# A change to a kernel

A Trainium2 kernel in raw Bass. Each change is traced through the code before it is run; then its result is given, and at the end why.

## The inputs

From the reference program:

~~~python
kernel_name = 'mk_vit_tower_d1_tok_img768_r4_be7ed4'
~~~

The reference program's inputs, by name, type and shape:

~~~text
x: float32 [64, 224, 224, 3]
L0_tok_W: float32 [768, 192]
L0_tok_b: float32 [192]
L0_attn_Wq: float32 [192, 192]
L0_attn_Wk: float32 [192, 192]
L0_attn_Wv: float32 [192, 192]
L0_attn_Wproj: float32 [192, 192]
L0_ffn_Wr: float32 [192, 8]
L0_ffn_w1: float32 [8, 192, 768]
L0_ffn_w3: float32 [8, 192, 768]
L0_ffn_w2: float32 [8, 768, 192]
L0_ffn_s1: float32 [192, 768]
L0_ffn_s3: float32 [192, 768]
L0_ffn_s2: float32 [768, 192]
~~~

## The kernel

This version passes the check below. Parts that the changes do not touch are left out, as marked.

~~~python
from contextlib import ExitStack
import numpy as np
import concourse.bass as bass
from concourse import mybir
ALU = mybir.AluOpType
ACT = mybir.ActivationFunctionType
AX = mybir.AxisListType
F32 = mybir.dt.float32
F16 = mybir.dt.float16
U32 = mybir.dt.uint32
I32 = mybir.dt.int32
B, GRID, PATCH = 64, 14, 16
S = GRID * GRID
N = B * S
D, NH, HD = 192, 12, 16
DP = PATCH * PATCH * 3
KP = DP // 128
TP = S // 2
UT = 4 * TP
UNITS = N // UT
PER = N // 128
E, INNER = 8, 768
MI = INNER // 128
CAP = -(-N * 2 * 5 // (E * 4))
SLOTS = E * CAP
EU = CAP // UT
KD = D // 2
# ... lines 28 to 31 left out
QK_SCALE = 2.0 ** 5
QW = 64
# ... lines 34 to 38 left out
FAR = S - NEAR
HELD = 64
# ... lines 41 to 49 left out
class Tally:
    def __init__(self):
        self.base, self.n = 0, 0
    def step(self, ins, sem):
        self.n += 1
        ins.then_inc(sem, 1)
# ... lines 56 to 64 left out
LN1T, QK, VV, YT, PROJ, X2T, ROUTE, TOK = (
# ... lines 66 to 79 left out
NB = 2
PAIRS = 2 * NH // 2
LAG = 4
ST = 512
SHARED = -(-N // ST)
TAIL = N - (SHARED - 1) * ST
XT = 128
XR = CAP // 8 - 3 * XT
XU = 3 * XT + XR
XUNITS = E * CAP // XU
XR16 = -(-XR // 16) * 16
SPARE = 3 * XT + XR16
def fills(kind, u, pos):
    def jobs(kind, before=99):
        return sum(1 for p in TURNS[kind] if p % NB == pos % NB and p < before)
    count = sum(jobs(k) for k in KINDS[:KINDS.index(kind)]) + jobs(kind, pos) + 1
    if kind == "mid":
        return count + (u - 1) * jobs("mid")
    return count + ((MIDS - 1) * jobs("mid") if KINDS.index(kind) > KINDS.index("mid") else 0)
# ... lines 99 to 103 left out
    return (kind in ("first", "mid", "late", "last"), kind in ("pro", "first", "mid", "late"),
            kind in ("mid", "late", "last", "end"), kind in ("pre", "pro", "first", "mid"))
# ... lines 106 to 128 left out
def over(ap, shape):
    while ap.ndim < len(shape):
        ap = ap.unsqueeze(1)
    return ap.to_broadcast(shape)
# ... lines 133 to 145 left out
    if kind in ("pro", "first"):
        return 1
    return prior + 2 if ahead else prior + 2 - slot
def attention(nc, dram):
    with ExitStack() as ctx:
        def sb(name, shape, dt=F32):
            return ctx.enter_context(nc.sbuf_tensor(name, shape, dt))
        def sem(name):
            return ctx.enter_context(nc.semaphore(name))
        def ps(name):
            return ctx.enter_context(nc.psum_tensor(name, [128, 512], F32))
# ... lines 157 to 159 left out
        w_qkv = sb("w_qkv", [KD, 2 * 3 * D])
        w_proj = sb("w_proj", [KD, 2 * D])
        w_route = sb("w_route", [128, 2 * E])
        rope = sb("rope", [128, 2 * 2 * (HD // 2)])
        ident = sb("ident", [128, 128])
        causal = sb("causal", [128, MASKED])
        zeros = sb("zeros", [128, SPARE * D // 128])
        h_new = [sb(f"h_new{s}", [128, 4, D]) for s in range(2)]
        h = [sb(f"h{s}", [128, 4, D]) for s in range(2)]
# ... lines 169 to 176 stand in the diff
        v = [sb(f"v{s}", [128, 4, NH, VW]) for s in range(2)]
        v_held = [sb(f"v_held{s}", [128, 2, 2, NH * VW]) for s in range(2)]
        x_pair = sb("x_pair", [128, 4, 2, PACKED])
        weights = sb("weights", [128, 4, 2, PACKED])
        x_product = sb("x_product", [128, 2, PACKED])
        recip = sb("recip", [128, 2, PACKED])
        den = sb("den", [128, 2, 2 * NH])
        y = sb("y", [128, 4, NH, HD])
        y_t = sb("y_t", [KD, 2 * UT + PAD])
# ... lines 186 to 194 left out
        bank = [ps(f"bank{b}") for b in range(NB)]
        score = [ctx.enter_context(nc.psum_tensor(f"score{b}", [128, 2, 512], F32)) for b in range(2)]
        y_sum = [ps(f"y_sum{b}") for b in range(2)]
        consts_in, zeroed, zero_set = sem("consts_in"), sem("zeroed"), sem("zero_set")
        patches_in = [sem(f"patches_in{s}") for s in range(2)]
        full = [sem(f"bank_full{b}") for b in range(NB)]
        free = [sem(f"bank_free{b}") for b in range(NB)]
        names = ("normed_ready roped scored copied_out gelued crossed multiplied_x inverted weighted floored attended "
                 "y_ready qk_rotated qk_hi spread_ready rstd_ready x2_ready vector_steps presets spacer biased h_kept x2t_spacer")
        (normed_ready, roped, scored, copied_out, gelued, crossed, multiplied_x, inverted, weighted, floored, attended,
         y_ready, qk_rotated, qk_hi, spread_ready, rstd_ready, x2_ready, vec, presets, spacer, biased, h_kept, x2t_spacer) = (
             map(sem, names.split()))
        rows_out = [sem(f"rows_out{s}") for s in range(2)]
        x2t_out = [sem(f"x2t_out{s}") for s in range(2)]
        logits_out = [sem(f"logits_out{s}") for s in range(2)]
        qk_turned = [[sem(f"qk_turned{i}{s}") for s in range(2)] for i in range(2)]
        held_in = [sem(f"held_in{s}") for s in range(2)]
# ... lines 212 to 215 left out
        def _(sp):
            for s in range(2):
                sp.dma_start(patches[s][:, 0:KP * UT], dram["patches"][s * 128:(s + 1) * 128, :]).then_inc(patches_in[s], 16)
            for dst, src in constants:
                sp.dma_start(dst[:], dram[src]).then_inc(consts_in, 16)
            def turn(kind, u, prior, slot):
                prev = 1 - slot
                pairs, has_next, has_prev, has_tokens = parts_of(kind)
# ... lines 224 to 228 left out
                if has_next:
# ... lines 230 to 232 left out
                    for pos in VV:
                        sp.wait_ge(free[pos % NB], fills(kind, u, pos))
                        sp.sem_inc(x2t_spacer, 1)
                    for b in range(2):
                        held = v_held[prev][HELD * b:HELD * b + HELD, :, b, :]
                        part = v[prev][0:HELD].rearrange("p (i b) h d -> p i b (h d)", b=2)[:, :, b, :]
                        sp.dma_start(held, part).then_inc(held_in[prev], 16)
# ... lines 240 to 259 left out
                if has_prev:
                    for pos in X2T:
                        sp.wait_ge(free[pos % NB], fills(kind, u, pos))
# ... lines 263 to 266 left out
                    sp.wait_ge(free[pos % NB], fills(kind, u, pos))
                    sp.sem_inc(x2t_spacer, 1)
                    sp.dma_start(dram["logits"][:, bass.ds((u - 1) * UT, UT)], logits[prev][:]).then_inc(logits_out[prev], 16)
# ... lines 270 to 275 left out
        def _(act):
# ... lines 277 to 280 left out
            act.dma_start(dram["table"].rearrange("(v s) c -> v (s c)", s=XU), dram["empty_table"]).then_inc(zeroed, 16)
            def turn(kind, u, prior, slot):
                prev = 1 - slot
                pairs, has_next, has_prev, has_tokens = parts_of(kind)
                def copy_out(pos, dst, rows, cols=UT):
                    act.wait_ge(full[pos % NB], fills(kind, u, pos))
                    nc.scalar.copy(dst, bank[pos % NB][0:rows, 0:cols]).then_inc(free[pos % NB], 1)
                def copy_scores(u, n, opens):
                    pair = PAIRS * u + n
                    act.wait_ge(scored, pair + 1)
                    if not opens:
                        act.wait_ge(weighted, pair - 3)
                    nc.scalar.activation(x_pair[:, n % 4], score[n % 2][:, :, 0:PACKED], ACT.Copy,
                                         scale=QK_SCALE ** -2).then_inc(copied_out, 1)
                for n in range(PAIRS):
                    if pairs and n < PAIRS - 1:
# ... lines 297 to 302 stand in the diff
                        if kind != "first" or n >= 4:
# ... lines 304 to 312 stand in the diff
                    if n in (3, 4) and has_next:
                        for t in range(2 * n - 6, 2 * n - 4):
                            copy_out(QK[t], qk_raw[:, t, :], 128, 2 * D)
                    if n in (4, 5) and has_next:
# ... lines 317 to 319 left out
                        act.wait_ge(full[pos % NB], fills(kind, u, pos))
# ... lines 321 to 324 left out
                        last.then_inc(free[pos % NB], 1)
# ... lines 326 to 328 left out
                    if n in (6, 7) and has_next:
                        if kind != "pro":
                            act.wait_ge(qk_turned[n - 6][slot], 32 * turned_uses(kind, u, prior, slot, False))
                        for t in range(2 * n - 12, 2 * n - 10):
                            act.wait_ge(qk_rotated, 4 * u + 5 + t)
                            for a, parts in ((0, slice(0, 3, 2)), (1, slice(0, 2))):
                                src = rotated[:, t, a * NH:(a + 1) * NH, :].unsqueeze(2).to_broadcast([128, NH, 2, HD])
                                nc.scalar.copy(heads_of(qk[:, t], a)[:, :, parts, :], src).then_inc(qk_hi, 1)
# ... lines 337 to 351 left out
        def _(dve):
            chain = Tally()
            def step(ins):
                chain.step(ins, vec)
            def settle():
                dve.wait_ge(vec, chain.value)
# ... lines 358 to 362 left out
            for s in range(2):
                nc.vector.memset(v[s][:], 1.0).then_inc(presets, 1)
                nc.vector.memset(v_held[s][:], 0.0).then_inc(presets, 1)
                nc.vector.memset(patches[s][:, KP * UT:KP * UT + PAD], 0.0).then_inc(presets, 1)
# ... lines 367 to 377 left out
            tables = rope[:].rearrange("p (a c f) -> p a c f", a=2, c=2)
# ... lines 379 to 389 left out
            def norm(which, nth, src, dst, ready):
                dve.wait_ge(rstd_ready, nth)
                for t in range(4):
                    nc.vector.tensor_scalar(dst[:, t, :], src[:, t, :], moments[:, which, t, 0:1],
                                            rstd[:, which, t:t + 1], ALU.subtract, ALU.mult).then_inc(ready, 1)
            def multiply_x(u, n):
                dve.wait_ge(copied_out, PAIRS * u + n + 1)
                nc.vector.scalar_tensor_tensor(x_product[:, n % 2], x_pair[:, n % 4, 0], SCORE_SCALE / 2,
                                               x_pair[:, n % 4, 1], ALU.mult, ALU.mult).then_inc(multiplied_x, 1)
            def weigh(u, n):
                dve.wait_ge(crossed, PAIRS * u + n + 1)
                dve.wait_ge(inverted, PAIRS * u + n + 1)
                nc.vector.tensor_tensor(weights[:, n % 4], weights[:, n % 4], over(recip[:, n % 2], [128, 2, PACKED]),
                                        ALU.mult).then_inc(weighted, 1)
            def floor(u, n):
                dve.wait_ge(weighted, PAIRS * u + n + 1)
                masked = weights[:, n % 4, :, 0:MASKED]
                nc.vector.scalar_tensor_tensor(masked, masked, FLOOR, over(causal[:], [128, 2, MASKED]),
                                               ALU.max, ALU.mult).then_inc(floored, 1)
            def outputs(u, image):
# ... lines 410 to 416 left out
                nc.vector.tensor_tensor(out, sums[:, :, 0:HD], den[:, 1, :].unsqueeze(2).to_broadcast([128, 2 * NH, HD]),
                                        ALU.mult).then_inc(y_ready, 1)
            def turn(kind, u, prior, slot):
                prev = 1 - slot
                pairs, has_next, has_prev, has_tokens = parts_of(kind)
                def out_of(jobs):
                    for pos in jobs[-NB:]:
                        dve.wait_ge(free[pos % NB], fills(kind, u, pos))
                for n in range(PAIRS):
                    if pairs:
                        pair = PAIRS * u + n
                        if n < PAIRS - 1:
                            if kind != "first" or n >= 1:
                                dve.wait_ge(inverted, pair)
                            multiply_x(u, n + 1)
                        elif has_next:
                            dve.wait_ge(inverted, pair)
# ... lines 434 to 438 left out
                    if pairs:
                        dve.wait_ge(multiplied_x, pair + 1)
                        if kind != "first" or n >= 2:
                            dve.wait_ge(weighted, pair - 1)
# ... lines 443 to 445 left out
                    if n == 0 and has_prev:
                        floor(u - 1, PAIRS - 1)
                    if n == 0 and has_next:
                        norm(0, token_root(u - 1), h_new[prev], normed, normed_ready)
# ... lines 450 to 471 stand in the diff
                        for t in range(2 * n - 12, 2 * n - 10):
                            dve.wait_ge(qk_hi, 8 * u + 8 + 2 * t + 2)
                            lo = qk[:, t, :, HD:HD + NH * QW].rearrange("p a (h x) -> p a h x", h=NH)[:, :, :, 0:HD]
                            hi = qk[:, t].rearrange("p a x -> p (a x)")[:, 0:2 * NH * QW]\
                                .rearrange("p (a h x) -> p a h x", a=2, h=NH)[:, :, :, 0:HD]
                            src = rotated[:, t].rearrange("p (a h) d -> p a h d", a=2)
                            nc.vector.tensor_tensor(lo, src, hi, ALU.subtract).then_inc(roped, 1)
                    if n == 5 and has_prev:
                        dve.wait_ge(rows_out[prev], 64 * prior + 64)
                        dve.wait_ge(h_kept, u)
                        for k, pos in enumerate(PROJ):
                            dve.wait_ge(full[pos % NB], fills(kind, u, pos))
                            new, old = (x[prev][:, 2 * k:2 * k + 2, :].rearrange("p t d -> p (t d)") for x in (h2, h))
                            nc.vector.tensor_tensor(new, bank[pos % NB][:, 0:2 * D], old, ALU.add)\
                              .then_inc(free[pos % NB], 1)
# ... lines 487 to 492 left out
                    if n == 11 and has_tokens:
                        dve.wait_ge(free[TOK[-1] % NB], fills(kind, u, TOK[-1]))
# ... lines 495 to 502 left out
        def _(pool):
# ... lines 504 to 516 left out
            def turn(kind, u, prior, slot):
                pairs, has_next, has_prev, has_tokens = parts_of(kind)
# ... lines 519 to 527 left out
        def _(pe):
# ... lines 529 to 534 left out
            def turn(kind, u, prior, slot):
                prev = 1 - slot
                pairs, has_next, has_prev, has_tokens = parts_of(kind)
# ... lines 538 to 643 left out
            def attend(kind, u, n, v, held):
# ... lines 645 to 649 left out
                for c, head in enumerate((at, at + 1)):
# ... lines 651 to 653 left out
                    far = v[0:FAR, 2 * image + 1].rearrange("p h d -> p (h d)")
# ... lines 655 to 663 left out
class RouteTensors:
    def __init__(self, ctx, nc):
        def sb(name, shape, dt=F32):
            return ctx.enter_context(nc.sbuf_tensor(name, shape, dt))
# ... lines 668 to 670 left out
        self.top, self.norm, self.best, self.w1, self.w2 = (
            sb(n, [128, PER]) for n in ("top", "norm", "best", "w1", "w2"))
        self.before = sb("before", [128, 128])
# ... lines 674 to 685 left out
        self.total, self.offset = (ctx.enter_context(nc.psum_tensor(n, [128, 512], F32)) for n in ("total", "offset"))
        (self.logits_in, self.bits_in, self.consts_in, self.entry_in, self.shifted, self.powered, self.vec, self.keyed,
         self.keys_out, self.keys_in, self.compared, self.totalled, self.settled, self.level_out, self.levels_in,
         self.enlarged, self.ranked, self.summed, self.placed, self.spacer) = (
            ctx.enter_context(nc.semaphore(n)) for n in (
# ... lines 691 to 698 left out
class RouteSteps:
    def __init__(self, nc, dve, R):
        self.nc, self.dve, self.R = nc, dve, R
    def step(self, ins):
        self.R.chain.step(ins, self.R.vec)
        self.dve.wait_ge(self.R.vec, self.R.chain.value)
# ... lines 705 to 717 left out
def choices(nc, dram, slot_of, entry, T, R):
    with nc.Block() as block:
# ... lines 720 to 738 left out
        def _(pool):
            n = 0
            pool.wait_ge(T.weights_hi, 3)
            for raw, hi, lo, last in lower_parts(T, 0):
                nc.gpsimd.tensor_scalar(raw, raw, WEIGHT_SCALE, None, ALU.mult).then_inc(R.enlarged, 1)
                pool.wait_ge(R.enlarged, n + 1)
                ins = nc.gpsimd.tensor_tensor(lo, raw, hi, ALU.subtract).then_inc(R.enlarged, 1)
# ... lines 746 to 750 left out
        def _(dve):
            S = RouteSteps(nc, dve, R)
            step, tt, ts, fold = S.step, S.tt, S.ts, S.fold
# ... lines 754 to 766 left out
            nc.vector.tensor_tensor(probs[:], probs[:], per_token(R.top), ALU.subtract).then_inc(R.shifted, 1)
# ... lines 768 to 784 left out
            nc.vector.scalar_tensor_tensor(key[:], scratch[:], -1.0, key[:], ALU.add, ALU.add).then_inc(R.keyed, 1)
            dve.wait_ge(R.entry_in, 16)
            shares = entry[:].bitcast(F32).rearrange("p (t c x) -> p t c x", c=2, x=2)
            for c, share in enumerate((w1, w2)):
                ts(shares[:, :, c, 1], share[:], 1.0 / (HIDDEN_SCALE * WEIGHT_SCALE), ALU.mult)
            for s in range(SERIAL):
                search_and_place(nc, dve, R, slot_of, s)
        @block.tensor
        def _(pe):
            pe.wait_ge(R.consts_in, 16 * len(ROUTE_CONSTANTS))
            for s in range(SERIAL):
# ... lines 796 to 801 stand in the diff
    if 1 <= s <= SEARCHED:
        pe.wait_ge(R.compared, min(TRIALS * s, TRIALS * ROUNDS + 1))
        nc.tensor.matmul(R.total[:, 0:TRIALS], R.same[:], R.count[:], start=True, stop=True).then_inc(R.totalled, 1)
    if s in (PLACING + 1, PLACING + 3):
        n = (s - PLACING) // 2
        pe.wait_ge(R.ranked, n + 1)
        nc.tensor.matmul(R.offset[:, n * E:n * E + E], R.before[:], R.running[:, :, PER - 1], start=True, stop=True)\
          .then_inc(R.summed, 1)
def search_and_place(nc, dve, R, slot_of, s):
    S = RouteSteps(nc, dve, R)
    step, tt, ts, fold = S.step, S.tt, S.ts, S.fold
# ... lines 813 to 816 left out
    def ranks(src):
        flat = [x[:].rearrange("p e t -> p (e t)") for x in (running, R.carry, src)]
        nc.vector.tensor_tensor_scan(flat[0], flat[1], flat[2], 0.0, ALU.mult, ALU.add).then_inc(R.ranked, 1)
    def slots_of(c, choice):
# ... lines 821 to 823 left out
        nc.vector.tensor_scalar(slots[:, :, c], R.best[:], float(SLOTS), None, ALU.add).then_inc(R.placed, 1)
        dve.wait_ge(R.placed, c + 1)
# ... lines 826 to 870 left out
WHOLE = tuple((t * 128, 128) for t in range(ST // 128))
SHORT = tuple((t * 128, 128) for t in range(TAIL // 128))
ROUTED = tuple((t * XT, XT) for t in range(3)) + ((3 * XT, XR),)
MOVED = (XT, XT, XT, XR16)
assert TAIL == 256 and SHARED % 2 == 1 and XUNITS == 8 * E and ROUTED[-1][0] + XR == XU
def columns_of(tiles):
    return tiles[-1][0] + tiles[-1][1]
class FfnTensors:
    pass
def ffn_weights(ctx, nc):
    def sb(name, shape, dt=F32):
        return ctx.enter_context(nc.sbuf_tensor(f"ffn_{name}", shape, dt))
    T = FfnTensors()
    T.raw = [sb(f"raw{n}", [128, 2 * INNER]) for n in (1, 3)] + [sb("raw2", [128, MI * D])]
    T.w_hi = [[sb(f"w{n}_hi{s}", [128, 2 * INNER], F16) for n in (1, 3)] + [sb(f"w2_hi{s}", [128, MI * D], F16)]
              for s in range(2)]
    T.w_lo = [[sb(f"w{n}_lo{s}", [128, 2 * INNER], F16) for n in (1, 3)] + [sb(f"w2_lo{s}", [128, MI * D], F16)]
              for s in range(2)]
# ... lines 889 to 895 stand in the diff
    T.near_hi, T.near_lo, T.far, T.far_again = ([T.tokens[s][:, k, :] for s in range(2)] for k in range(4))
    T.silu = sb("silu", [128, 2, ST])
    T.hidden = sb("hidden", [128, 2, ST])
    T.hidden_hi = [sb(f"hidden_hi{s}", [128, MI, ST], F16) for s in range(2)]
    T.hidden_lo = [sb(f"hidden_lo{s}", [128, MI, ST], F16) for s in range(2)]
# ... lines 901 to 906 stand in the diff
def load_weights(sp, dram, T, e):
    for dst, src in zip(T.raw, ("w1", "w3", "w2")):
        sp.dma_start(dst[:], dram[src][bass.ds(e * 128, 128), :]).then_inc(T.raw_in, 16)
def weights_hi(nc, T, ws, mats=(0, 1, 2)):
    for n in mats:
        nc.scalar.activation(T.w_hi[ws][n][:], T.raw[n][:], ACT.Copy, scale=WEIGHT_SCALE).then_inc(T.weights_hi, 1)
def lower_parts(T, ws, mats=(0, 1, 2)):
    near, far, whole = slice(0, INNER), slice(INNER, 2 * INNER), slice(0, MI * D)
    parts_of_mat = ((near, far), (near, far), (whole,))
    for n in mats:
        parts = parts_of_mat[n]
        for part in parts:
            yield T.raw[n][:, part], T.w_hi[ws][n][:, part], T.w_lo[ws][n][:, part], part is parts[-1]
def weights_lo(nc, T, ws, mats=(0, 1, 2)):
    for raw, hi, lo, last in lower_parts(T, ws, mats):
        ins = nc.vector.scalar_tensor_tensor(lo, raw, WEIGHT_SCALE, hi, ALU.mult, ALU.subtract)
        if last:
            ins.then_inc(T.weights_lo, 1)
def tokens_hi(nc, T, slot, near, far, n):
    nc.scalar.activation(T.near_hi[slot][:, 0:n], near, ACT.Copy, scale=TOKEN_SCALE).then_inc(T.tokens_hi, 1)
    nc.scalar.activation(T.far_again[slot][D - 128:128, 0:n], far[D - 128:128], ACT.Copy, scale=TOKEN_SCALE)
    nc.scalar.activation(T.far[slot][:, 0:n], far, ACT.Copy, scale=TOKEN_SCALE).then_inc(T.tokens_hi, 1)
def tokens_lo(nc, dve, T, g, slot, near, far, n):
    dve.wait_ge(T.tokens_hi, 2 * g + 2)
    nc.vector.scalar_tensor_tensor(T.near_lo[slot][:, 0:n], near, TOKEN_SCALE, T.near_hi[slot][:, 0:n],
# ... lines 932 to 963 stand in the diff
            pe.wait_ge(T.out_used, 2 * g + n + 1)
        at, rows = tiles[t]
        out = T.out[n][0:rows, c * D:(c + 1) * D]
        hi, lo = T.hidden_hi[slot][:, m, at:at + rows], T.hidden_lo[slot][:, m, at:at + rows]
        nc.tensor.matmul(out, hi, w_hi[:, m, :], start=(m == 0), stop=False)
        nc.tensor.matmul(out, hi, w_lo[:, m, :], start=False, stop=False)
        last = nc.tensor.matmul(out, lo, w_hi[:, m, :], start=False, stop=(m == MI - 1))
# ... lines 971 to 983 stand in the diff
        if m == split_at:
# ... lines 985 to 998 stand in the diff
            lo(m - 1)
        if m == split_at:
            split()
        if m % 2 and behind_pair is not None:
# ... lines 1003 to 1013 stand in the diff
    def expert(e, ws):
        for i in range(8):
            unit(e, ws, 8 * e + i, 4 * e + i // 2, i)
    expert(0, 1)
    with eng.Fori(0, (E - 2) // 2) as pair:
        expert(2 * pair + 1, 0)
        expert(2 * pair + 2, 1)
    expert(E - 1, 0)
def opening(e, i):
    return isinstance(e, int) and e == 0 and i == 0
def closing(e, i, last):
    return isinstance(e, int) and e == E - 1 and i >= last
def ffn(nc, dram, T, R, slot_of, entry):
    with ExitStack() as ctx:
        def sb(name, shape, dt=F32):
# ... lines 1029 to 1035 stand in the diff
        rows = [sb(f"tokens{s}", [128, 4, D]) for s in range(2)]
        done = [sb(f"done{s}", [128, 4, D]) for s in range(2)]
        ids = [sb(f"ids{i}", [128, 4, 2], U32) for i in range(8)]
        split_rows = [sb(f"split_rows{s}", [128, 4, 4 * 128], F16) for s in range(2)]
# ... lines 1040 to 1046 stand in the diff
        block = ctx.enter_context(nc.Block())
        def shared_rows(ap, g, tiles):
            return ap[bass.ds(g * ST, columns_of(tiles)), :].rearrange("(t p) d -> p t d", p=128)
        @block.sync
        def _(sp):
            def unit(g, half, slot, tiles):
                n = columns_of(tiles)
                sp.wait_ge(T.tokens_lo, 2 * g + 2)
                sp.sem_inc(load_spacer, 1)
                sp.dma_start(x_t[slot][:, :, 0:n], columns(dram["x2_t"], g * ST, n)).then_inc(xt_in[slot], 16)
                sp.wait_ge(T.out_used, 2 * g)
                sp.sem_inc(load_spacer, 1)
                sp.dma_start(base[slot][:, 0:len(tiles), :], shared_rows(dram["h2"], g, tiles))\
                  .then_inc(base_in[slot], 16)
                if isinstance(g, int) and g == 0:
                    sp.wait_ge(T.weights_lo, 3)
                    load_weights(sp, dram, T, 0)
            shared_units(sp, unit)
            def load_ids(v, i):
                for at, width in ((0, 3), (3, 1)):
                    part = dram["table"][bass.ds(v * XU + at * XT, width * (XT if at == 0 else XR)), :]
                    height = XT if at == 0 else XR
                    sp.dma_start(ids[i][0:height, at:at + width, :], part.rearrange("(p t) c -> p t c", t=width))\
# ... lines 1070 to 1077 stand in the diff
                sp.wait_ge(split_lo, v + 1)
                sp.sem_inc(load_spacer, 1)
                sp.wait_ge(T.gated, 2 * MI * (SHARED + v - 1))
                sp.sem_inc(load_spacer, 1)
                for t, height in enumerate(MOVED):
# ... lines 1083 to 1099 left out
        def _(pool):
            pool.wait_ge(R.settled, 1)
            pool.dma_start(dram["level"], R.level[:]).then_inc(R.level_out, 16)
            pool.wait_ge(R.level_out, 16)
            each = dram["level"].rearrange("(e c) x -> c e x", c=CHUNKS)[0:1]
            pool.dma_start(R.levels[:], each.to_broadcast([128, E, 2])).then_inc(R.levels_in, 16)
# ... lines 1106 to 1119 stand in the diff
                pool.sem_inc(spacer, 1)
                for t, height in enumerate(MOVED):
                    nc.gpsimd.indirect_dma_start(
                        out=rows[slot][0:height, t, :], out_offset=None, in_=dram["x2"][:, :],
                        in_offset=bass.IndirectOffsetOnAxis(ap=ids[i][0:height, t, 0:1], axis=0),
                        bounds_check=N + SPARE - 1, oob_is_err=False).then_inc(rows_in[slot], 16)
            def scatter(v, i):
                slot = i % 2
                pool.wait_ge(T.out_used, 2 * (SHARED + v) + 4)
                pool.sem_inc(spacer, 1)
                for t, height in enumerate(MOVED):
                    nc.gpsimd.indirect_dma_start(
# ... lines 1132 to 1134 left out
                        compute_op=ALU.add).then_inc(scattered[slot], 16)
# ... lines 1136 to 1141 left out
            def routed(e, ws, v, half, i):
# ... lines 1143 to 1146 left out
                if opening(e, 0) and i == 1:
                    for s in range(2):
                        pool.wait_ge(sums_out[s], 16 * (SHARED // 2 + 2 - s))
# ... lines 1150 to 1156 left out
            pool.wait_ge(scattered[0], 64 * XUNITS // 2)
            pool.sem_inc(spacer, 1)
            scatter(XUNITS - 1, 7)
            pool.wait_ge(scattered[1], 64 * XUNITS // 2)
        @block.tensor
        def _(pe):
# ... lines 1163 to 1189 stand in the diff
                act.wait_ge(T.out_used, 2 * g + 4)
                act.dma_start(shared_rows(dram["out"], g, tiles), sums[slot][:, 0:len(tiles), :])\
                   .then_inc(sums_out[slot], 16)
            def split_shared(half, slot, n):
                act.wait_ge(xt_in[slot], 16 * half + 16)
                tokens_hi(nc, T, slot, x_t[slot][:, 0, 0:n], x_t[slot][:, 1, 0:n], n)
            def split(half, slot, first):
                act.wait_ge(rows_in[1 - slot], 64 * half + 64)
                if not first:
                    act.wait_ge(tokens_in[slot], 64 * half)
                src, out = rows[1 - slot], split_rows[slot]
                nc.scalar.activation(out[:, :, 0:128], src[:, :, 0:128], ACT.Copy, scale=TOKEN_SCALE).then_inc(split_hi, 1)
                nc.scalar.activation(out[:].rearrange("p t (b x) -> p t b x", x=64)[:, :, 4:8:3, :],
                                     src[:, :, 128:D].unsqueeze(2).to_broadcast([128, 4, 2, 64]), ACT.Copy,
                                     scale=TOKEN_SCALE).then_inc(split_hi, 1)
# ... lines 1205 to 1219 left out
            def unit(g, half, slot, tiles):
                def split_next():
                    if tiles is SHORT:
                        split(0, 1, True)
                    elif isinstance(g, int) and g == SHARED - 2:
# ... lines 1225 to 1231 stand in the diff
                    act.wait_ge(T.raw_in, 96)
                    weights_hi(nc, T, 1)
            shared_units(act, unit)
            def routed(e, ws, v, half, i):
                g = SHARED + v
# ... lines 1237 to 1243 stand in the diff
                if opening(e, i):
                    store(g - 1, 0, SHORT)
                else:
                    put(v - 1, half - (1 - i % 2), e if i else e - 1, (i - 1) % 8, opening(e, 0) and i in (1, 2))
            expert_units(act, routed)
            put(XUNITS - 1, XUNITS // 2 - 1, E - 1, 7, False)
            for s in range(2):
                act.wait_ge(sums_out[s], 16 * (SHARED // 2 + 2 - s))
        @block.vector
        def _(dve):
# ... lines 1254 to 1265 left out
            def split(v, slot):
                dve.wait_ge(split_hi, 2 * v + 2)
                src, out = rows[1 - slot], split_rows[slot]
                nc.vector.scalar_tensor_tensor(out[:, :, 128:256], src[:, :, 0:128], TOKEN_SCALE, out[:, :, 0:128],
                                               ALU.mult, ALU.subtract)
                nc.vector.scalar_tensor_tensor(out[:, :, 320:384], src[:, :, 128:D], TOKEN_SCALE, out[:, :, 256:320],
                                               ALU.mult, ALU.subtract).then_inc(split_lo, 1)
            def add(g, half, slot, tiles):
# ... lines 1274 to 1276 left out
                for n in range(2):
                    dve.wait_ge(T.out_full, 2 * g + n + 1)
                    nc.vector.scalar_tensor_tensor(
# ... lines 1280 to 1282 left out
                        ALU.mult, ALU.add).then_inc(T.out_used, 1)
            split_shared(0, 0, ST)
            def unit(g, half, slot, tiles):
                def split_next():
                    if tiles is SHORT:
                        split(0, 1)
                    elif isinstance(g, int) and g == SHARED - 2:
                        split_shared(g + 1, 0, TAIL)
                    else:
# ... lines 1292 to 1298 stand in the diff
                if isinstance(g, int) and g == SHARED - 2:
                    dve.wait_ge(T.weights_hi, 6)
                    weights_lo(nc, T, 1)
            shared_units(dve, unit)
            def routed(e, ws, v, half, i):
                g = SHARED + v
# ... lines 1305 to 1311 stand in the diff
                if opening(e, i):
                    add(g - 1, SHARED // 2, 0, SHORT)
            expert_units(dve, routed)
def build(nc, dram):
    with (nc.sbuf_tensor("slot_of", [128, PER * 2], U32) as slot_of,
          nc.sbuf_tensor("entry", [128, PER * 2 * 2], U32) as entry):
        attention(nc, dram)
        with ExitStack() as ctx:
# ... lines 1320 to 1323 left out
def rope_table():
# ... lines 1325 to 1327 left out
    table = np.stack([np.cos(angle), np.sin(angle)], 1).astype(np.float32) * np.float32(QK_SCALE)
# ... lines 1329 to 1340 left out
def layout(x, L0_tok_W, L0_tok_b, L0_attn_Wq, L0_attn_Wk, L0_attn_Wv, L0_attn_Wproj, L0_ffn_Wr, L0_ffn_w1, L0_ffn_w3,
           L0_ffn_w2, L0_ffn_s1, L0_ffn_s3, L0_ffn_s2):
    p = x.reshape(UNITS, 2, GRID, PATCH, GRID, PATCH * 3).transpose(0, 3, 5, 1, 2, 4).reshape(UNITS, KP, 128, UT)
    split = np.arange(D).reshape(NH, HD // 2, 2).transpose(0, 2, 1).reshape(-1)
# ... lines 1345 to 1371 left out
def kernel(**inputs):
# ... lines 1373 to 1376 left out
    dram = {n: nc.dram_tensor("in_" + n, a.shape, mybir.dt.from_np(a.dtype), kind="ExternalInput").ap()
            for n, a in arrays.items()}
    for n, shape, dt in (("h2", (N, D), F32), ("x2", (N + SPARE, D), F32), ("x2_t", (2 * 128, N), F32),
                         ("table", ((XUNITS + 2) * XU, 2), U32), ("logits", (E, N), F32), ("keys", (E, N), F32),
                         ("level", (128, 2), I32)):
        dram[n] = nc.dram_tensor("dram_" + n, shape, dt, kind="Internal").ap()
    dram["out"] = nc.dram_tensor("out_rows", (N + SPARE, D), F32, kind="ExternalOutput").ap()
# ... lines 1384 to 1386 left out
~~~

## The check

Each version is built for the chip and then run in the instruction-level simulator with its race detector on. The run must end, and the outputs must be finite and agree with the reference within bounds. A version can fail by a data race, a semaphore race, a deadlock, NaN or inf, wrong values, a read of memory that it has not written, or a refusal by the build. The simulator fills memory that was never written with NaN and refuses most reads of bytes that still belong to an earlier tile.

## Change 1, to the kernel above

~~~diff
--- before.py
+++ after.py
@@ -169,8 +169,8 @@
         normed = sb("normed", [128, 4, D])
         normed_t = sb("normed_t", [KD, 2 * UT + PAD])
         qk_raw = sb("qk_raw", [128, 4, 2 * D])
-        by_cos = [sb(f"by_cos{s}", [128, 2 * NH, 2, HD // 2]) for s in range(2)]
-        by_sin = [sb(f"by_sin{s}", [128, 2 * NH, 2, HD // 2]) for s in range(2)]
+        by_cos = sb("by_cos", [128, 2, 2 * NH, 2, HD // 2])
+        by_sin = sb("by_sin", [128, 2, 2 * NH, 2, HD // 2])
         rotated = sb("rotated", [128, 4, 2 * NH, HD])
         qk = sb("qk", [128, 4, 2, NH * QW + HD], F16)
         qk_t = [sb(f"qk_t{s}", [128, NH * QKU + PAD], F16) for s in range(2)]
@@ -297,6 +297,9 @@
                         copy_scores(u, n + 1, kind == "first" and n < 3)
                     if n == PAIRS - 1 and has_next:
                         copy_scores(u + 1, 0, kind == "pro")
+                    if n == 3 and has_next:
+                        for k, pos in enumerate(LN1T):
+                            copy_out(pos, normed_t[:, k * UT:(k + 1) * UT], KD)
                     if pairs:
                         pair = PAIRS * u + n
                         act.wait_ge(copied_out, pair + 1)
@@ -304,9 +307,6 @@
                             act.wait_ge(attended, pair - 3)
                         nc.scalar.activation(weights[:, n % 4], x_pair[:, n % 4], ACT.Gelu, scale=SCORE_SCALE)\
                           .then_inc(gelued, 1)
-                    if n == 3 and has_next:
-                        for k, pos in enumerate(LN1T):
-                            copy_out(pos, normed_t[:, k * UT:(k + 1) * UT], KD)
                     if n in (2, 3, 7, 8) and has_tokens:
                         k = (2, 3, 7, 8).index(n)
                         copy_out(TOK[k], h_new[slot][:, k, :], 128, D)
@@ -450,22 +450,19 @@
                     if n == 1 and has_prev:
                         outputs(u - 1, 1)
                     if n in (3, 4) and has_next:
-                        shape = [128, 2 * NH, 2, HD // 2]
+                        t = 2 * (n - 3)
                         for i in range(2):
-                            t = 2 * (n - 3) + i
-                            dve.wait_ge(free[QK[t] % NB], fills(kind, u, QK[t]))
-                            src = qk_raw[:, t, :].rearrange("p (h c f) -> p h c f", h=2 * NH, c=2)
-                            if i == 0:
-                                settle()
-                            step(nc.vector.tensor_tensor(by_cos[i][:], src, over(tables[:, i, 0, :], shape), ALU.mult))
-                            step(nc.vector.tensor_tensor(by_sin[i][:], src, over(tables[:, i, 1, :], shape), ALU.mult))
+                            dve.wait_ge(free[QK[t + i] % NB], fills(kind, u, QK[t + i]))
                         settle()
-                        for i in range(2):
-                            t = 2 * (n - 3) + i
-                            step(nc.vector.tensor_tensor(rotated[:, t, :, 0:HD // 2], by_cos[i][:, :, 0, :],
-                                                         by_sin[i][:, :, 1, :], ALU.subtract))
-                            step(nc.vector.tensor_tensor(rotated[:, t, :, HD // 2:HD], by_cos[i][:, :, 1, :],
-                                                         by_sin[i][:, :, 0, :], ALU.add))
+                        src = qk_raw[:, t:t + 2, :].rearrange("p i (g f) -> p i g f", f=HD // 2)
+                        for c, out in enumerate((by_cos, by_sin)):
+                            table = tables[:, :, c, :].unsqueeze(2).to_broadcast([128, 2, 4 * NH, HD // 2])
+                            step(nc.vector.tensor_tensor(out[:].rearrange("p i h c f -> p i (h c) f"), src, table, ALU.mult))
+                        settle()
+                        step(nc.vector.tensor_tensor(rotated[:, t:t + 2, :, 0:HD // 2], by_cos[:, :, :, 0, :],
+                                                     by_sin[:, :, :, 1, :], ALU.subtract))
+                        step(nc.vector.tensor_tensor(rotated[:, t:t + 2, :, HD // 2:HD], by_cos[:, :, :, 1, :],
+                                                     by_sin[:, :, :, 0, :], ALU.add))
                         settle()
                         dve.sem_inc(qk_rotated, 2)
                     if n in (6, 7) and has_next:
@@ -796,6 +793,7 @@
                 add_counts(nc, pe, R, s)
 SEARCHED = ROUNDS + 1
 PLACING = SEARCHED + 2
+FLYING = 3
 ROUTING = 5
 assert SERIAL + 3 * ROUTING >= PLACING + 6 and ROUTING % 2 == 1 and (SHARED - 2 - ROUTING) % 2 == 0
 def add_counts(nc, pe, R, s):
@@ -889,7 +887,7 @@
     T.raw_in, T.weights_hi, T.weights_lo = (
         ctx.enter_context(nc.semaphore(n)) for n in ("raw_in", "weights_hi", "weights_lo"))
     return T
-def ffn_units(ctx, nc, T):
+def ffn_units(ctx, nc, T, R):
     def sb(name, shape, dt=F32):
         return ctx.enter_context(nc.sbuf_tensor(f"ffn_{name}", shape, dt))
     T.tokens = [sb(f"tokens{s}", [128, 4, ST], F16) for s in range(2)]
@@ -901,6 +899,8 @@
     T.gate, T.up, T.out = (
         [ctx.enter_context(nc.psum_tensor(f"ffn_{name}{b}", [128, 512], F32)) for b in range(2)]
         for name in ("gate", "up", "out"))
+    T.gate.append(R.total)
+    T.up.append(R.offset)
     (T.gated, T.silued, T.multiplied, T.hi_ready, T.lo_ready, T.out_full, T.out_used, T.tokens_hi, T.tokens_lo) = (
         ctx.enter_context(nc.semaphore(n)) for n in (
             "gated", "silued", "multiplied", "hi_ready", "lo_ready", "out_full", "out_used", "tokens_hi", "tokens_lo"))
@@ -932,32 +932,37 @@
                                    ALU.mult, ALU.subtract).then_inc(T.tokens_lo, 1)
     low = T.far[slot][D - 128:128, 0:n]
     nc.vector.scalar_tensor_tensor(low, far, TOKEN_SCALE, low, ALU.mult, ALU.subtract).then_inc(T.tokens_lo, 1)
-def tensor_pair(nc, pe, T, g, slot, ws, n, pair):
+def units_group(g):
+    return 2 if isinstance(g, int) and g < ROUTING else 3
+def tensor_group(nc, pe, T, g, slot, ws, n, part, group):
+    chunks = range(group * part, group * part + group)
+    after_pairs = group == 3 and isinstance(g, int) and g == ROUTING
     near_hi, near_lo, far, far_again = (x[slot][:, 0:n] for x in (T.near_hi, T.near_lo, T.far, T.far_again))
     top, low = slice(0, D - 128), slice(D - 128, 128)
-    for m in (2 * pair, 2 * pair + 1):
-        pe.wait_ge(T.multiplied, MI * g + m + 1)
+    for m in chunks:
+        pe.wait_ge(T.multiplied, MI * g + m + 3 - (2 if after_pairs and m < 2 else group))
         near = slice(m * 128, (m + 1) * 128)
         beyond = slice(INNER + m * 128, INNER + (m + 1) * 128)
-        for out, hi, lo in ((T.gate[m % 2], T.w_hi[ws][0], T.w_lo[ws][0]), (T.up[m % 2], T.w_hi[ws][1], T.w_lo[ws][1])):
+        for out, hi, lo in ((T.gate[m % group], T.w_hi[ws][0], T.w_lo[ws][0]),
+                            (T.up[m % group], T.w_hi[ws][1], T.w_lo[ws][1])):
             out = out[:, 0:n]
             nc.tensor.matmul(out, hi[:, near], near_hi, start=True, stop=False)
             nc.tensor.matmul(out, hi[:, near], near_lo, start=False, stop=False)
             nc.tensor.matmul(out, lo[:, near], near_hi, start=False, stop=False)
             nc.tensor.matmul(out, hi[:, beyond], far, start=False, stop=False)
-    for m in (2 * pair, 2 * pair + 1):
+    for m in chunks:
         beyond = slice(INNER + m * 128, INNER + (m + 1) * 128)
-        nc.tensor.matmul(T.gate[m % 2][:, 0:n], T.w_lo[ws][0][top, beyond], far[top], start=False, stop=True)\
+        nc.tensor.matmul(T.gate[m % group][:, 0:n], T.w_lo[ws][0][top, beyond], far[top], start=False, stop=True)\
           .then_inc(T.gated, 1)
-        nc.tensor.matmul(T.up[m % 2][:, 0:n], T.w_lo[ws][1][low, beyond], far_again[low], start=False, stop=True)\
+        nc.tensor.matmul(T.up[m % group][:, 0:n], T.w_lo[ws][1][low, beyond], far_again[low], start=False, stop=True)\
           .then_inc(T.gated, 1)
-def tensor_out(nc, pe, T, g, slot, ws, tiles, third):
-    if third == 0:
+def tensor_out(nc, pe, T, g, slot, ws, tiles, part, parts):
+    if part == 0:
         pe.wait_ge(T.lo_ready, MI * g + MI + 2)
     w_hi, w_lo = (w[ws][2][:].rearrange("p (m n) -> p m n", m=MI) for w in (T.w_hi, T.w_lo))
     per = len(tiles) // 2
-    share = len(tiles) * MI // 3
-    for k in range(third * share, (third + 1) * share):
+    share = len(tiles) * MI // parts
+    for k in range(part * share, (part + 1) * share):
         t, m = divmod(k, MI)
         n, c = divmod(t, per)
         if m == 0 and c == 0:
@@ -971,13 +976,16 @@
         if m == MI - 1 and c == per - 1:
             last.then_inc(T.out_full, 1)
 def scalar_unit(nc, act, T, g, slot, n, split, split_at):
+    group = units_group(g)
     def hi(m):
         act.wait_ge(T.multiplied, MI * g + m + 3)
         nc.scalar.copy(T.hidden_hi[slot][:, m, 0:n], T.hidden[:, m % 2, 0:n]).then_inc(T.hi_ready, 1)
+    if split_at is None:
+        split()
     for m in range(MI):
         act.wait_ge(T.gated, 2 * (MI * g + m + 1))
         act.wait_ge(T.multiplied, MI * g + m + 1)
-        nc.scalar.activation(T.silu[:, m % 2, 0:n], T.gate[m % 2][:, 0:n], ACT.Silu,
+        nc.scalar.activation(T.silu[:, m % 2, 0:n], T.gate[m % group][:, 0:n], ACT.Silu,
                              scale=1.0 / (TOKEN_SCALE * WEIGHT_SCALE)).then_inc(T.silued, 1)
         if m:
             hi(m - 1)
@@ -985,14 +993,17 @@
             split()
     hi(MI - 1)
 def vector_unit(nc, dve, T, g, slot, n, split, split_at, behind_pair=None):
+    group = units_group(g)
     def lo(m):
         dve.wait_ge(T.hi_ready, MI * g + m + 1)
         nc.vector.tensor_tensor(T.hidden_lo[slot][:, m, 0:n], T.hidden[:, m % 2, 0:n], T.hidden_hi[slot][:, m, 0:n],
                                 ALU.subtract).then_inc(T.lo_ready, 1)
+    if split_at is None:
+        split()
     for m in range(MI):
         dve.wait_ge(T.silued, MI * g + m + 1)
         dve.wait_ge(T.lo_ready, MI * g + m + 1)
-        nc.vector.scalar_tensor_tensor(T.hidden[:, m % 2, 0:n], T.up[m % 2][:, 0:n],
+        nc.vector.scalar_tensor_tensor(T.hidden[:, m % 2, 0:n], T.up[m % group][:, 0:n],
                                        HIDDEN_SCALE / (TOKEN_SCALE * WEIGHT_SCALE), T.silu[:, m % 2, 0:n],
                                        ALU.mult, ALU.mult).then_inc(T.multiplied, 1)
         if m:
@@ -1003,11 +1014,12 @@
             behind_pair(m // 2)
     lo(MI - 1)
 def shared_units(eng, unit):
-    for g in range(ROUTING):
+    ahead = ROUTING + 2
+    for g in range(ahead):
         unit(g, g // 2, g % 2, WHOLE)
-    with eng.Fori(0, (SHARED - 2 - ROUTING) // 2) as j:
-        unit(2 * j + ROUTING, j + ROUTING // 2, 1, WHOLE)
-        unit(2 * j + ROUTING + 1, j + ROUTING // 2 + 1, 0, WHOLE)
+    with eng.Fori(0, (SHARED - 2 - ahead) // 2) as j:
+        unit(2 * j + ahead, j + ahead // 2, 1, WHOLE)
+        unit(2 * j + ahead + 1, j + ahead // 2 + 1, 0, WHOLE)
     unit(SHARED - 2, (SHARED - 3) // 2, 1, WHOLE)
     unit(SHARED - 1, (SHARED - 1) // 2, 0, SHORT)
 def expert_units(eng, unit):
@@ -1029,7 +1041,7 @@
             return ctx.enter_context(nc.sbuf_tensor(name, shape, dt))
         def sem(name):
             return ctx.enter_context(nc.semaphore(name))
-        ffn_units(ctx, nc, T)
+        ffn_units(ctx, nc, T, R)
         x_t = [sb(f"x_t{s}", [128, 2, ST]) for s in range(2)]
         base = [sb(f"base{s}", [128, 4, D]) for s in range(2)]
         sums = [sb(f"sums{s}", [128, 4, D]) for s in range(2)]
@@ -1040,7 +1052,7 @@
         xt_in, base_in, sums_out, rows_in, scattered, tokens_in = (
             [sem(f"{n}{s}") for s in range(2)] for n in (
                 "xt_in", "base_in", "sums_out", "rows_in", "scattered", "routed_in"))
-        dispatched = [sem(f"dispatched{k}") for k in range(2)]
+        dispatched = [sem(f"dispatched{k}") for k in range(FLYING)]
         ids_in = [sem(f"ids_in{i}") for i in range(8)]
         pads_in, blanked, split_hi, split_lo, spacer, load_spacer = map(sem, (
             "pads_in", "blanked", "split_hi", "split_lo", "pool_spacer", "load_spacer"))
@@ -1070,8 +1082,8 @@
                       .then_inc(ids_in[i], 16)
             for i in range(8):
                 sp.dma_start(ids[i][XR:XR16, 3, :], dram["pads"]).then_inc(pads_in, 16)
-            for k in range(2):
-                sp.wait_ge(dispatched[k], 16 * PER)
+            for k in range(FLYING):
+                sp.wait_ge(dispatched[k], 16 * len(range(k, 2 * PER, FLYING)))
             for i in range(4):
                 load_ids(i, i)
             def turn_split(v, slot):
@@ -1106,14 +1118,14 @@
             pool.wait_ge(R.placed, 2)
             pool.sem_inc(spacer, 1)
             for n in range(2 * PER):
-                if n >= 2:
-                    pool.wait_ge(dispatched[n % 2], 16 * (n // 2))
+                if n >= FLYING:
+                    pool.wait_ge(dispatched[n % FLYING], 16 * (n // FLYING))
                     pool.sem_inc(spacer, 1)
                 nc.gpsimd.indirect_dma_start(
                     out=dram["table"][:, :],
                     out_offset=bass.IndirectOffsetOnAxis(ap=slot_of[:, n:n + 1], axis=0),
                     in_=entry[:, 2 * n:2 * n + 2], in_offset=None, bounds_check=SLOTS - 1, oob_is_err=False)\
-                  .then_inc(dispatched[n % 2], 16)
+                  .then_inc(dispatched[n % FLYING], 16)
             def gather(uses, i):
                 slot = i % 2
                 pool.wait_ge(ids_in[i], 32 * uses + 32)
@@ -1163,27 +1175,29 @@
             pe.wait_ge(R.consts_in, 16 * len(ROUTE_CONSTANTS))
             def unit(g, half, slot, tiles):
                 pe.wait_ge(T.tokens_lo, 2 * g + 6)
-                for part in range(3):
-                    tensor_pair(nc, pe, T, g, slot, 0, columns_of(tiles), part)
+                if isinstance(g, int) and g == ROUTING:
+                    pe.wait_ge(R.placed, 2)
+                group = units_group(g)
+                for part in range(MI // group):
+                    tensor_group(nc, pe, T, g, slot, 0, columns_of(tiles), part, group)
                     if isinstance(g, int) and g < ROUTING:
                         add_counts(nc, pe, R, SERIAL + 3 * g + part)
                     if not (isinstance(g, int) and g == 0):
-                        tensor_out(nc, pe, T, g - 1, 1 - slot, 0, WHOLE, part)
+                        tensor_out(nc, pe, T, g - 1, 1 - slot, 0, WHOLE, part, MI // group)
             shared_units(pe, unit)
             def routed(e, ws, v, half, i):
                 g = SHARED + v
                 if i == 0:
                     pe.wait_ge(T.weights_lo, 3 * e + 6)
                 pe.wait_ge(tokens_in[1 - i % 2], 64 * half + 64)
-                for part in range(3):
-                    tensor_pair(nc, pe, T, g, 1 - i % 2, ws, XU, part)
+                for part in range(2):
+                    tensor_group(nc, pe, T, g, 1 - i % 2, ws, XU, part, 3)
                     if opening(e, i):
-                        tensor_out(nc, pe, T, g - 1, 0, 0, SHORT, part)
+                        tensor_out(nc, pe, T, g - 1, 0, 0, SHORT, part, 2)
                     else:
-                        tensor_out(nc, pe, T, g - 1, i % 2, 1 - ws if i == 0 else ws, ROUTED, part)
+                        tensor_out(nc, pe, T, g - 1, i % 2, 1 - ws if i == 0 else ws, ROUTED, part, 2)
             expert_units(pe, routed)
-            for part in range(3):
-                tensor_out(nc, pe, T, SHARED + XUNITS - 1, 0, 0, ROUTED, part)
+            tensor_out(nc, pe, T, SHARED + XUNITS - 1, 0, 0, ROUTED, 0, 1)
         @block.scalar
         def _(act):
             def store(g, slot, tiles):
@@ -1225,7 +1239,7 @@
                         split_shared(half + 1, 0, TAIL)
                     else:
                         split_shared(half + slot, 1 - slot, ST)
-                scalar_unit(nc, act, T, g, slot, columns_of(tiles), split_next, 1 if tiles is SHORT else 3)
+                scalar_unit(nc, act, T, g, slot, columns_of(tiles), split_next, None if tiles is SHORT else 2 if units_group(g) == 3 else 3)
                 if not (isinstance(g, int) and g == 0):
                     store(g - 1, 1 - slot, WHOLE)
                 if isinstance(g, int) and g == SHARED - 2:
@@ -1237,7 +1251,7 @@
                 def split_next():
                     if not closing(e, i, 7):
                         split(half + i % 2, i % 2, opening(e, i))
-                scalar_unit(nc, act, T, g, 1 - i % 2, XU, split_next, 1)
+                scalar_unit(nc, act, T, g, 1 - i % 2, XU, split_next, None)
                 if i in (1, 2, 3) and not closing(e, i, 0):
                     act.wait_ge(T.raw_in, 48 * e + 144)
                     weights_hi(nc, T, 1 - ws, (i - 1,))
@@ -1292,7 +1306,8 @@
                         split_shared(g + 1, 1 - slot, ST)
                 def behind_pair(part):
                     search_and_place(nc, dve, R, slot_of, SERIAL + 3 * g + part)
-                vector_unit(nc, dve, T, g, slot, columns_of(tiles), split_next, 1 if tiles is SHORT else 3,
+                vector_unit(nc, dve, T, g, slot, columns_of(tiles), split_next,
+                            None if tiles is SHORT else 2 if units_group(g) == 3 else 3,
                             behind_pair if isinstance(g, int) and g < ROUTING else None)
                 if not (isinstance(g, int) and g == 0):
                     add(g - 1, half - (1 - slot), 1 - slot, WHOLE)
@@ -1305,7 +1320,7 @@
                 def split_next():
                     if not closing(e, i, 7):
                         split(v + 1, i % 2)
-                vector_unit(nc, dve, T, g, 1 - i % 2, XU, split_next, 1)
+                vector_unit(nc, dve, T, g, 1 - i % 2, XU, split_next, None)
                 if i in (1, 2, 3) and not closing(e, i, 0):
                     dve.wait_ge(T.weights_hi, 3 * e + 6 + i)
                     weights_lo(nc, T, 1 - ws, (i - 1,))
~~~

### Trace

1. Diff, in order.
- `by_cos`, `by_sin`: two tensors each become one with an `i` axis, same bytes.
- ACT attention: the two LN1T `copy_out` at n == 3 move ahead of the Gelu of pair 3.
- DVE rope: eight multiplies/adds per n become four; the waits on both QK banks come first.
- `FLYING = 3`; `dispatched` gains a semaphore; the waits in sync and pool change.
- `ffn_units` takes R; `R.total` and `R.offset` become `T.gate[2]`, `T.up[2]`.
- `tensor_pair` becomes `tensor_group` (2 or 3 chunks); `tensor_out` is cut in `parts`.
- `scalar_unit`/`vector_unit`: bank index `m % group`; `split_at` None, 2 or 3.
- `shared_units`: 7 units unrolled ahead of the loop instead of 5.
- PE waits `R.placed, 2` at g == 5; the last `tensor_out` is one part.

2. Rope shapes. HD//2 = 8, 2*NH = 24. `src` is `qk_raw[:, t:t+2, :]` as [128, 2, 48, 8]; `out` rearranged is [128, 2, 48, 8]; `table` is [128, 2, 1, 8] broadcast to the same shape. Table index i pairs with t+i, as the old `tables[:, i, ...]` did for t = 2*(n-3)+i. c = 0 is cosine into `by_cos`, c = 1 sine into `by_sin`. Legal rank? Partition plus three free dims; the unchanged `lo` subtraction has [p, a, h, x] with non-mergeable steps, and the Trainium skill names three 3-D patterns for this layout and a 4-D tensor layout in general. The outputs `rotated[:, t:t+2, :, 0:8]` have steps 384, 16, 1 and the inputs the same, so i and h even merge.

3. Rope ordering. Can a multiply overwrite `by_cos` while the previous add reads it? The `settle()` before the multiplies waits for all counted steps. Multiplies are followed by `settle()` before the subtract, and the subtract/add by `settle()` before `sem_inc(qk_rotated, 2)`. Two of these per turn still give 4, matching `4 * u + 5 + t`. Fewer steps reach `vec`; `step` counts each into `chain.n`, and `settle` takes `chain.value`, whose body is left out.

Could waiting for both banks first block? ACT does both `copy_out(QK[t])` of one n consecutively, and neither was released by the old first multiplies, which only incremented `vec`. Closed.

4. LN1T before Gelu 3. The copies wait `full` for LN1T, which follows `norm` at DVE n == 0. Would PE need Gelu 3 to get there? Gelu 3 feeds `crossed`, `weighted` and then the attend of pair 3. `copy_scores` of pair 4 is still issued before the LN1T copies, so the `copied_out` waits for scoring up to pair 6 are not held. With LAG = 4 the attend of pair 3 would belong near n = 7; the PE order itself is left out. DVE's norm at n == 0 comes after waits on `weighted` of at most pair, not on pair 3. No cycle appears in the printed lines.

5. Shared schedule. N = 12544, SHARED = 25, TAIL = 256. ahead = 7, trips (25-2-7)/2 = 8. j = 0: g = 7, half 3, slot 1; g = 8, half 4, slot 0. j = 7: g = 21, half 10; g = 22, half 11. Then g = 23, half 11, slot 1; g = 24, half 12, slot 0. All match g//2 and g%2. A register g is at least 7, so `units_group` returning 3 is right.

6. Gate/up bank reuse. `hi(m)` waits `multiplied` at MI*g+m+3 for chunk m, so the count starts with 2 preset. Pairs: wait MI*g+m+1, chunk m-2 done, same as before. Triples: wait MI*g+m, chunk m-3 done; MI = 6 is divisible by 3, so bank m%3 was last used by chunk m-3 across units too. Middle: g = 10, m = 4 waits 64, meaning chunk index 61 = (10, 1), bank 1. Correct.

Transition g = 5: m = 0 uses bank 0, last used by (4, 4); wait 31 gives 29 done, through index 28 = (4, 4). m = 1 uses bank 1, last (4, 5) = index 29; wait 32 gives 30 done. m = 2 takes bank 2, wait 32. m = 3 takes bank 0, last (5, 0) = index 30; wait 33 gives 31 done. Correct.

Does a group wait on itself? Group 0 needs at most index -1 relative to the unit, group 1 needs chunks 0 to 2, whose `gated` increments were issued in group 0. No cycle. `multiplied` implies `silued`, so ACT has finished with gate too.

7. `R.total`/`R.offset` reuse. Both are [128, 512] F32, one bank each; 6 + 2 = 8 banks, nothing new allocated. Writers are `add_counts`, PE only, called in `choices` and for g < 5. Readers are DVE search steps; all but the last read of `R.total` go through `RouteSteps.step`, which waits on every step. `slots_of` increments `placed` after `best` is made, and `placed` reaches 2 on the second choice. PE waits `R.placed, 2` before the first use of bank 2. The line reading offset is left out, but it must precede `R.best` in the slot computation. Deadlock? The assertion places all steps before g == 5: DVE needs only PE work of g <= 4 or earlier, already issued, so PE may block at g = 5 safely, even with `tensor_out(4)` pending.

8. `tensor_out` shares. WHOLE and ROUTED: 24/2 = 12, tiles 0,1 then 2,3. SHORT: 12/2 = 6, one tile each. g < 5: 3 parts of 8. Unit 5 writes out(4) in 2 parts. Final: 24 in one part. Each k is done once, and `out_full` still comes once per n. The wait `2*g+n+1` on `out_used` needs the previous unit's n, done by add/put at the end of the preceding unit. Matmuls complete in program order per the Trainium skill (TensorE page), so hidden slots remain protected through `gated`.

9. Splits. Shared g >= 5, m == 2: ACT has waited `gated` of unit g, so PE has finished unit g-1, the last reader of tokens[1-slot]. DVE does multiply 2 and lo(1) before waiting `tokens_hi`; ACT does hi(1) first. PE group 1 needs multiply 2 at most, issued. No cycle.

None case: ACT has not waited `gated` of this unit. Does the split overwrite PE's tokens? `split` writes `split_rows`, not `T.tokens`. Its guard is `tokens_in[slot]` at 64*half. The sync DMA into tokens waits `T.gated` at 2*MI*(SHARED+v-1), complete through unit SHARED+v-2, independently of where the split stands.

Starvation? For g = 24, ACT waits `rows_in[0]` before any Silu. That needs ids, which sync loads after its unit 24: `out_used` 48 = 2 preset + 23 units, through add(22), done in unit 23. Dispatch needs `placed`, long done. In routed unit v the split needs gather v+1; `put(v-1)` followed the split before too, so scatters are in the same relation. The pool loop order is left out, but no printed gather wait depends on `gated` of unit v. Last unit: `closing` makes `split_next` empty.

10. Dispatch. 2*PER = 196. Counts for k = 0, 1, 2: 66, 65, 65. Sync waits `16 * len(range(k, 196, 3))`, exact. Pool at n = 3 waits 16 on semaphore 0, at n = 195 waits 1040 = 16*65 on semaphore 0, n = 0..192. One DMA per semaphore in flight, as the Trainium skill's DMA page asks. Each choice has its own slot or is skipped by `bounds_check`, so a third in flight writes other rows.

11. Forecast. All recounted thresholds agree. The riskiest access is PE's write to `R.total`/`R.offset` at g = 5, m = 2, closed by `pe.wait_ge(R.placed, 2)` together with `multiplied` at 32. Residual doubt lies in the unprinted pool and PE orders for the earlier split and the earlier LN1T copy. A pass is expected.

Verdict before the run: it passes the check (chance of passing: 85 in 100).

### Result

The version passed the check.

## Why change 1 passed

A near version failed with a data race:

~~~text
PsumBankConflict: PSUM bank conflict (core 0): PE WRITE(ffn_gate0) and the earlier Activation READ(ffn_gate0) both use PSUM bank 2, partitions 0-31, and nothing orders them: the earlier instruction is Activation instruction #1748 and engine PE is only synchronized with Activation instructions through #1747.
Prior Instruction I-34362 : ACT Activation wait:S[multiplied]>=29 out=[dt.float32@ffn_silu_set:[[1024, 128], [1, 512]]] in=[dt.float32@ffn_gate0_set:[[512, 128], [1, 512]], 0, 0.000244140625, 0] func=ActivationFunctionType.Silu  update:S[silued]++1
[cut]
~~~

From that version to this one:

~~~diff
--- before.py
+++ after.py
@@ -1015,9 +1015,10 @@
     lo(MI - 1)
 def shared_units(eng, unit):
-    for g in range(ROUTING):
+    ahead = ROUTING + 2
+    for g in range(ahead):
         unit(g, g // 2, g % 2, WHOLE)
-    with eng.Fori(0, (SHARED - 2 - ROUTING) // 2) as j:
-        unit(2 * j + ROUTING, j + ROUTING // 2, 1, WHOLE)
-        unit(2 * j + ROUTING + 1, j + ROUTING // 2 + 1, 0, WHOLE)
+    with eng.Fori(0, (SHARED - 2 - ahead) // 2) as j:
+        unit(2 * j + ahead, j + ahead // 2, 1, WHOLE)
+        unit(2 * j + ahead + 1, j + ahead // 2 + 1, 0, WHOLE)
     unit(SHARED - 2, (SHARED - 3) // 2, 1, WHOLE)
     unit(SHARED - 1, (SHARED - 1) // 2, 0, SHORT)
~~~

The weakest place is gate bank 0 when the unit size changes from pairs to triples at g == 5. Its last user is chunk (4, 4), index 28, whose Silu waits `multiplied` >= 29. `tensor_group` tightens the wait here with `after_pairs`, which subtracts 2 instead of 3: m = 0 then waits MI*5 + 0 + 1 = 31. With the two preset counts that means 29 products are done, index 28 among them. The product waits for its Silu, so the read of `ffn_gate0` is over.

`after_pairs` needs `isinstance(g, int) and g == ROUTING`. In the near version `eng.Fori` started at ROUTING, so unit 5 had a loop-variable g and the test was false. PE waited only for 30, which is index 27. The message fits: the unordered reader of `ffn_gate0` is the Silu with `multiplied` >= 29, Activation #1748, and PE is synchronized only through #1747. `ahead = ROUTING + 2` unrolls units 5 and 6, so g is a Python int there, and the odd start keeps the slot parity. The same unrolling also enables the `R.placed` wait before bank 2 is used; no message covers that wait (not run alone).

The deciding rule is the code's build-time type test. The ban on unordered access by two engines to one PSUM bank and quadrant comes from the message and from the Trainium skill's PSUM page.

On a chip. No chip run of this version is shown, and a pass in the simulator leaves that open.

The trace in hindsight. The forecast was right. Step 6 decided it: the wait of 31 at g = 5, m = 0 recounts to 29 products, index 28 = (4, 4), which is the Silu in the near message. Step 6 uses the stricter wait (31 instead of 30) without saying that it fires only because step 5's seven units are unrolled with an int g. Step 11 ranks `R.total`/`R.offset` as riskiest, while the near run broke on gate bank 0. Steps 3, 4, 7 and 9 lean on left-out lines (`chain.value`, the PE order, the offset read, the pool order). Step 10's "Each choice has its own slot" does too. The pass settles these doubts for the simulator only.

To carry over. When a wait or guard is chosen by `isinstance(g, int) and g == ...`, check that this unit is unrolled and not a loop trip. At a change of bank rotation, recount the wait for each bank's last user under the old rotation.
